# A change to a kernel

A Trainium2 kernel in raw Bass. Each change is traced through the code before it is run; then its result is given, and at the end why.

## The inputs

The reference program's inputs, by name, type and shape:

~~~text
x: float32 [8, 512, 1024]
cond_2048: float32 [8, 1024]
L0_cond_Wq: float32 [16, 512, 32]
L0_cond_Wk: float32 [16, 512, 32]
L0_cond_Wv: float32 [16, 512, 32]
L0_cond_Wo: float32 [512, 512]
L1_cond_coupling: float32 [1024, 1024]
L1_cond_bias: float32 [1024]
~~~

## The kernel

This version passes the check below. Parts that the changes do not touch are left out, as marked.

~~~python
import concourse.bass as bass
from concourse import mybir
from contextlib import ExitStack
import struct
F32 = mybir.dt.float32
F16 = mybir.dt.float16
I32 = mybir.dt.int32
ALU = mybir.AluOpType
ACT = mybir.ActivationFunctionType
AX = mybir.AxisListType
P = 128
B = 8
T = 512
N = 1024
NC = N // P
KT = T // P
DK = 32
VROW = 2 * DK
COLS = NC * B
BANK = 512
NBANK = 8
HALVES = N // BANK
TILES = BANK // P
MASKED = -1e30
DT, EPS, ALPHA, BETA, CLAMP = 0.01, 0.08, 0.7, 0.8, 20.0
SHIFT = ALPHA / BETA
STAGES = 4
STEPS = T
RISE = DT / 2 * EPS
STEP = [DT / 2, DT / 2, DT, DT / 6]
THIRD = 5592405 / 2 ** 24
G1 = [1 - BETA * RISE, 1.0, 0.0]
G2 = [1 - BETA * RISE * G1[0], -BETA * RISE * G1[1], 1.0]
G3 = [1 - 2 * BETA * RISE * G2[0], -2 * BETA * RISE * G2[1], -2 * BETA * RISE * G2[2]]
P_SUM = [(k == 0) + 2 * G1[k] + 2 * G2[k] + G3[k] for k in range(3)]
Q_SUM = [-DT * RISE * G2[0], 1 - DT * RISE * G2[1], 2 - DT * RISE * G2[2]]
def single(x):
    return struct.unpack("f", struct.pack("f", x))[0]
CURVE = single(-STEP[3] / 3)
OFFSET = single((STEP[3] + THIRD) / CURVE)
Q_STEP = [single(THIRD * Q_SUM[1]), single(Q_SUM[2] / Q_SUM[1])]
Q_KEPT = 1 - THIRD - Q_STEP[0] * Q_STEP[1] - (CURVE * OFFSET - STEP[3] - THIRD)
P_ALL = 1 + P_SUM[2]
CHUNKS = [(0, 3), (3, 8)]
NCH = len(CHUNKS)
ORDER = [(0, 0), (0, 1), (1, 0), (1, 1)]
PARTS = 2
FIRST, REST = range(PARTS)
SQ = 32
STRIPS = P // SQ
ROWS = PARTS * B
PE_STAGES = 2
UNROLLED = 2
TANH_EXP = 12
TANH_SCALE = 2.0 ** TANH_EXP
COUP_EXP = 14
UNIT_EXP = TANH_EXP + COUP_EXP
FORECASTS = [1.0, 1.5, 2.0]
DRIVE_LOADS = 8
MATRICES = 4
FILLED = MATRICES + 8
STORE_STEPS = 32
def build(nc, x, x_pt, cond, cond_p, wq, wk, wv, wo, coupling_t, bias_p, out_pt):
    ctx = ExitStack()
    with ctx:
        def sb(name, shape, dt=F32):
            return ctx.enter_context(nc.sbuf_tensor(name, shape, dt))
        def sem(name):
            return ctx.enter_context(nc.semaphore(name))
# ... lines 70 to 74 left out
        xb = sb("xb", [P, KT, N])
# ... lines 76 to 105 left out
        def state():
            first = next(states)
            return xb_cols[:, first:first + COLS]
# ... lines 109 to 111 left out
        bounds = units[:, 8:12]
        q_st = [state() for s in range(STAGES)]
# ... lines 114 to 117 left out
        cubic = state()
        base = state()
        z = state()
        z2 = state()
        z3 = state()
        z_first_part = state()
# ... lines 124 to 127 left out
        p_st = state()
        p_raw = state()
        bias_b = state()
        drive_b = [state() for k in range(2)]
        drive_p = state()
        g0 = state()
        y = state()
        y_less = state()
        q_share = state()
        rise = state()
        q_sum = [state() for k in range(3)]
        p_sum = [state() for k in range(4)]
        z_rest = state()
        ps = ctx.enter_context(nc.psum_tensor("ps", [P, NBANK, BANK], F32))
        score_ps = [ps[:, 0:2, :].rearrange("p a n -> p (a n)"), ps[:, 2:4, :].rearrange("p a n -> p (a n)")]
# ... lines 143 to 165 left out
        coup_low = sem("coup_low")
        setup = sem("setup")
        qkv_done = sem("qkv_done")
        q_ready = sem("q_ready")
# ... lines 170 to 183 left out
        out_done = sem("out_done")
        out_added = sem("out_added")
        product_done = [sem(f"product_done{j}") for j in range(NCH)]
        product_turned = [sem(f"product_turned{j}") for j in range(NCH)]
        q_next = [sem(f"q_next{j}") for j in range(NCH)]
        tanh_ready = [sem(f"tanh_ready{j}") for j in range(NCH)]
        first_ready = [sem(f"first_ready{j}") for j in range(NCH)]
        rest_ready = [sem(f"rest_ready{j}") for j in range(NCH)]
        start_ready = sem("start_ready")
        start_done = sem("start_done")
        start_turned = sem("start_turned")
        forecast_ready = sem("forecast_ready")
        hat_ready = sem("hat_ready")
        square_ready = sem("square_ready")
        cubic_ready = sem("cubic_ready")
        base_ready = sem("base_ready")
        z_ready = sem("z_ready")
        z_rest_ready = sem("z_rest_ready")
        p_ready = sem("p_ready")
        q_share_ready = sem("q_share_ready")
        clipped = sem("clipped")
        traced = sem("traced")
        drive_p_ready = sem("drive_p_ready")
        def cols(t, blocks):
            return t[:, B * blocks[0]:B * blocks[1]]
        def by_block(t, blocks):
            return cols(t, blocks).rearrange("p (c b) -> p c b", b=B)
        def product(stage, j):
            w = CHUNKS[j][1] - CHUNKS[j][0]
            return ps[:, NCH * (stage % 2) + j, 0:w * SQ]
        def turned_sum(j, part):
            return turned_sums[:, CHUNKS[j][0]:CHUNKS[j][1], B * part:B * (part + 1)]
        def first_sums():
            return turned_sums[:, :, B * FIRST:B * (FIRST + 1)]
        def all_blocks(t):
            return t.rearrange("p (c b) -> p c b", b=B)
        def tanh_part(parity, j, part):
            return tanh_parts[:, parity, CHUNKS[j][0]:CHUNKS[j][1], B * part:B * (part + 1)]
        def coup_stage(c):
            first = T - (NC - c) * N // COLS
            return steps[:, first:first + N // COLS, :].rearrange("p t c -> p (t c)")
        def coup_strip(c, g):
            return coup_stage(c).rearrange("p (c g i) -> p g c i", g=STRIPS, i=SQ)[:, g, :, :]
        def wait_if_any(engine, semaphore, count):
            if not (isinstance(count, int) and count == 0):
                engine.wait_ge(semaphore, count)
        block = ctx.enter_context(nc.Block())
        @block.sync
        def _(sp):
            for i, w in enumerate((wq, wk, wv)):
                sp.dma_start(w_qkv[:, :, DK * i:DK * (i + 1)],
                             w.rearrange("(c p) d -> p c d", p=P)).then_inc(consts_loaded, 16)
            sp.dma_start(cond_sb[:, :, :], cond_p).then_inc(consts_loaded, 16)
            sp.dma_start(bias_sb[:, :], bias_p).then_inc(consts_loaded, 16)
            def load(b):
                wait_if_any(sp, qkv_done, b)
                sp.dma_start(xb[:, :, :], x[bass.ds(b, 1), :, :].rearrange("o (c p) n -> p (o c) n", p=P))\
                  .then_inc(x_loaded, 16)
                wait_if_any(sp, k_ready, b)
                wait_if_any(sp, mask_row_ready, b)
                sp.dma_start(mask_bc[:, :], cond[bass.ds(b, 1), :].broadcast_to([DK + 1, N]))\
                  .then_inc(mask_loaded, 16)
            load(0)
            for c in range(NC):
                sp.dma_start(coup_stage(c), coupling_t[P * c:P * (c + 1), :]).then_inc(coup_loaded[c], 16)
            for i in range(DRIVE_LOADS):
                if i == DRIVE_LOADS - DRIVE_LOADS // 4:
                    sp.wait_ge(coup_high, NC)
                    sp.wait_ge(coup_low, NC)
                s = slice(i * T // DRIVE_LOADS, (i + 1) * T // DRIVE_LOADS)
                sp.dma_start(steps[:, s, :], x_pt[:, s, :]).then_inc(drive_loaded, 16)
            with sp.Fori(1, B) as b:
                load(b)
            with sp.Fori(0, T // STORE_STEPS) as i:
                sp.wait_ge(traced, i * STORE_STEPS + (1 + STORE_STEPS))
                sp.dma_start(out_pt[:, bass.ds(i * STORE_STEPS, STORE_STEPS), :],
                             steps[:, bass.ds(i * STORE_STEPS, STORE_STEPS), :]).then_inc(stored, 16)
            sp.wait_ge(stored, 16 * (T // STORE_STEPS))
        @block.gpsimd
        def _(pool):
            nc.gpsimd.memset(ident[:, :], 0.0).then_inc(pool_ready, 1)
            pool.wait_ge(pool_ready, 1)
            nc.gpsimd.memset(stack[:, :, :], 0.0).then_inc(pool_ready, 1)
            pool.wait_ge(pool_ready, 2)
            nc.gpsimd.affine_select(out=ident[:, :], in_=ident[:, :], compare_op=ALU.not_equal, fill=1.0,
                                    base=0, pattern=[[-1, P]], channel_multiplier=1).then_inc(pool_ready, 1)
            pool.wait_ge(pool_ready, 3)
            nc.gpsimd.affine_select(out=stack[:, :, :], in_=stack[:, :, :], compare_op=ALU.not_equal,
                                    fill=1.0, base=0, pattern=[[-DK, P // DK], [-1, DK]],
                                    channel_multiplier=1).then_inc(pool_ready, 1)
            fills = [(wo_sum[:, :], 0.0), (ones_row[:, :], 1.0), (head_t[:, :], 0.0),
                     (q_aug[:, :], 0.0), (k_aug[:, :], 0.0), (q_aug[DK:DK + 1, :], 1.0),
                     (drive[:, 0, :], 0.0), (drive[:, 1 + T:3 + T, :], 0.0)]
            for i, (buffer, value) in enumerate(fills):
                pool.wait_ge(pool_ready, 4 + i)
                nc.gpsimd.memset(buffer, value).then_inc(pool_ready, 1)
        @block.scalar
        def _(act):
            act.dma_start(probs[:, :, :].rearrange("p a (c n) -> p (a c) n", n=T),
                          wo.rearrange("(c p) n -> p c n", p=P)).then_inc(wo_loaded, 16)
            def copy_turned(b, t):
                act.wait_ge(turned[1], b * NC + (t + 1))
                q0 = P * (t % TILES)
                if t % TILES == 0:
                    wait_if_any(act, head_done, b * HALVES + t // TILES)
                nc.scalar.activation(probs_t[:, 4:8, q0:q0 + P],
                                     turn_ps[1].rearrange("p (k q) -> p k q", q=P), ACT.Copy)\
                  .then_inc(turned_copied[1], 1)
            def copy_q_v(b):
                act.wait_ge(qkv_done, b + 1)
                nc.scalar.activation(q_aug[0:DK, :], qkv_ps[0:DK, :], ACT.Copy).then_inc(q_ready, 1)
                nc.scalar.activation(v_t[:, :], qkv_ps[2 * DK:3 * DK, :], ACT.Copy).then_inc(v_copied, 1)
            def copy_head(b, half):
                act.wait_ge(head_done, b * HALVES + (half + 1))
                wait_if_any(act, out_done, b * NC + TILES * half)
                nc.scalar.activation(head_t[:, :], head_ps, ACT.Copy).then_inc(head_ready, 1)
            def attend(b, more):
                for t in range(NC):
                    act.wait_ge(max_ready, b * NC + (t + 1))
                    if t < 2:
                        wait_if_any(act, turned[1], b * NC)
                    else:
                        act.wait_ge(turned[1], b * NC + (t - 1))
                    nc.scalar.activation(probs[:, t % 2, :], score_ps[t % 2], ACT.Exp,
                                         bias=neg_max[:, t:t + 1],
# ... lines 309 to 316 left out
                copy_head(b, 1)
            act.wait_ge(pool_ready, FILLED)
            copy_q_v(0)
            act.wait_ge(scale_ready, 1)
            for c in range(NC):
                for g in range(STRIPS):
                    last = nc.scalar.activation(coup[:, c, 0, g, :, :], coup_strip(c, g), ACT.Copy,
                                                scale=coup_scale[:, 0:1])
                last.then_inc(coup_high, 1)
            attend(0, True)
            with act.Fori(1, B - 1) as b:
                attend(b, True)
            attend(B - 1, False)
            def tanh(q, j, count):
                act.wait_ge(q_next[j], count)
                nc.scalar.activation(cols(tanh_sb, CHUNKS[j]), cols(q, CHUNKS[j]), ACT.Tanh, scale=unit_of[1.0])\
                  .then_inc(tanh_ready[j], 1)
            def first_part_as_now(parity, j, count):
                act.wait_ge(tanh_ready[j], count)
                nc.scalar.activation(tanh_part(parity, j, FIRST), by_block(tanh_sb, CHUNKS[j]), ACT.Copy,
                                     scale=TANH_SCALE).then_inc(first_ready[j], 1)
            def first_part_from_forecast(parity, factor, forecasts, made):
                act.wait_ge(forecast_ready, forecasts)
                nc.scalar.activation(tanh_hat[:, :], forecast[:, :], ACT.Tanh, scale=unit_of[factor])\
                  .then_inc(hat_ready, 1)
                act.wait_ge(hat_ready, forecasts)
                act.wait_ge(rest_ready[NCH - 1], made)
                for j in range(NCH):
                    nc.scalar.activation(tanh_part(parity, j, FIRST), by_block(tanh_hat, CHUNKS[j]), ACT.Copy,
                                         scale=TANH_SCALE).then_inc(first_ready[j], 1)
            unit_of = {}
            act.wait_ge(unit_ready, 1)
            for i, factor in enumerate(FORECASTS):
                unit_of[factor] = act.alloc_register(f"unit{i}")
                act.load(unit_of[factor], unit[0:1, i:i + 1].bitcast(I32))
            for j in range(NCH):
                tanh(q_st[0], j, 1)
            for j in range(NCH):
                act.wait_ge(tanh_ready[j], 1)
                nc.scalar.activation(tanh_part(1, j, FIRST), by_block(tanh_sb, CHUNKS[j]), ACT.Copy,
                                     scale=TANH_SCALE).then_inc(start_ready, 1)
            for j in range(NCH):
                first_part_as_now(0, j, 1)
            nc.scalar.activation(square[:, :], q_st[0][:, :], ACT.Square, scale=unit_of[1.0]).then_inc(square_ready, 1)
            with act.Fori(1, 1 + STAGES * STEPS, STAGES * UNROLLED) as now:
                for u in range(STAGES * UNROLLED):
                    s = u % STAGES
                    following = (s + 1) % STAGES
                    parity = following % 2
                    made = act.snap(now + 1)
                    q = q_st[following] if following else q_raw
                    for j in range(NCH):
                        tanh(q, j, made)
                        if following % 2 == 1:
                            first_part_as_now(parity, j, made)
                    if following == 0:
                        act.wait_ge(clipped, act.snap(now >> 2))
                    nc.scalar.activation(square[:, :], q_st[following][:, :], ACT.Square, scale=unit_of[1.0]).then_inc(square_ready, 1)
                    if following % 2 == 1:
                        first_part_from_forecast(1 - parity, 2.0 if following == 1 else 1.5, act.snap(made >> 1), made)
                    if s == 0:
                        nc.scalar.activation(q_share[:, :], q_st[0][:, :], ACT.Copy, scale=Q_KEPT)\
                          .then_inc(q_share_ready, STAGES)
                    now = made
        @block.tensor
        def _(pe):
# ... lines 383 to 389 left out
            def scores(b, t):
                if t == 1:
                    wait_if_any(pe, probs_ready, b * NC)
                if t >= 2:
                    pe.wait_ge(probs_ready, b * NC + (t - 1))
                for h in range(HALVES):
                    last = nc.tensor.matmul(score_ps[t % 2][:, BANK * h:BANK * (h + 1)],
                                            q_aug[:, P * t:P * (t + 1)], k_aug[:, BANK * h:BANK * (h + 1)],
                                            start=True, stop=True)
                last.then_inc(scores_done, 1)
# ... lines 400 to 426 left out
            def output(b, t):
                pe.wait_ge(head_ready, b * HALVES + (t // TILES + 1))
                if t % TILES >= 2:
                    pe.wait_ge(out_added, b * NC + (t - 1))
                q0 = P * (t % TILES)
                nc.tensor.matmul(out_ps[t % 2], head_t[:, q0:q0 + P], wo_sum[:, :], start=True, stop=True)\
                  .then_inc(out_done, 1)
            def project(b):
                pe.wait_ge(x_loaded, b * 16 + 16)
                if not isinstance(b, int) or b > 0:
                    pe.wait_ge(probs_ready, b * NC - 1)
                for h in range(HALVES):
                    for c in range(KT):
                        last = nc.tensor.matmul(qkv_ps[0:3 * DK, BANK * h:BANK * (h + 1)], w_qkv[:, c, :],
                                                xb[:, c, BANK * h:BANK * (h + 1)],
                                                start=(c == 0), stop=(c == KT - 1))
                last.then_inc(qkv_done, 1)
# ... lines 444 to 479 left out
            attend(0, True)
            with pe.Fori(1, B - 1) as b:
                attend(b, True)
            attend(B - 1, False)
            def products(s, kj, j, begins, ends):
                n0, n1 = CHUNKS[j]
                for k in range(*CHUNKS[kj]):
                    for part in range(PARTS):
                        for g in range(STRIPS):
                            last = nc.tensor.matmul(
                                product(s, j)[SQ * g:SQ * g + ROWS, :],
                                tanh_parts[:, s % 2, k, :],
                                coup[:, k, part, g, n0:n1, :].rearrange("p c i -> p (c i)"),
                                start=begins and k == CHUNKS[kj][0] and part == 0,
                                stop=ends and k == CHUNKS[kj][1] - 1 and part == PARTS - 1,
                                tile_position=(0, SQ * g), skip_group_check=True)
                return last
            pe.wait_ge(start_ready, NCH + 1)
            for kj, j in ORDER:
                last = products(1, kj, j, kj == 0, kj == NCH - 1)
            last.then_inc(start_done, 1)
            with pe.Fori(1, 1 + STAGES * STEPS, PE_STAGES) as now:
                for s in range(PE_STAGES):
                    seen = [False] * NCH
                    left = [NCH] * NCH
                    for place, (kj, j) in enumerate(ORDER):
                        if not seen[kj]:
                            pe.wait_ge(first_ready[kj], now)
                            pe.wait_ge(rest_ready[kj], now)
                            seen[kj] = True
                        left[j] -= 1
                        last = products(s, kj, j, left[j] == NCH - 1, left[j] == 0)
                        if left[j] == 0:
                            last.then_inc(product_done[j], 1)
                        if place == len(ORDER) // 2:
                            after = pe.snap(now + 1)
                    now = after
        @block.vector
        def _(dve):
            V = nc.vector
            def axpy(out, a, factor, c, op1=ALU.add):
                return V.scalar_tensor_tensor(out=out, in0=a, scalar=factor, in1=c, op0=ALU.mult, op1=op1)
            dve.wait_ge(pool_ready, MATRICES)
            for g in range(STRIPS):
# ... lines 524 to 528 left out
            def row_max(b, t):
                dve.wait_ge(scores_done, b * NC + (t + 1))
                V.tensor_reduce(neg_max[:, t:t + 1], score_ps[t % 2], AX.X, ALU.max, negate=True)\
                 .then_inc(max_ready, 1)
            def copy_turned_low(b, t):
                dve.wait_ge(turned[0], b * NC + (t + 1))
                q0 = P * (t % TILES)
                if t % TILES == 0:
                    wait_if_any(dve, head_done, b * HALVES + t // TILES)
                V.tensor_copy(probs_t[:, 0:4, q0:q0 + P], turn_ps[0].rearrange("p (k q) -> p k q", q=P))\
                 .then_inc(turned_copied[0], 1)
            def scale_rows(b, half):
                r = slice(TILES * half, TILES * (half + 1))
                dve.wait_ge(probs_ready, b * NC + TILES * (half + 1))
                V.reciprocal(inv_sum[:, r], row_sum[:, r]).then_inc(inv_ready, 1)
                dve.wait_ge(inv_ready, b * HALVES + (half + 1))
                V.tensor_tensor(row_scale[:, r].rearrange("p (c o) -> p c o", o=1),
                                inv_sum[:, r].rearrange("p (c o) -> p c o", o=1),
                                cond_sb[:, r, bass.ds(b, 1)], ALU.mult).then_inc(row_scale_ready, 1)
            def add_output(b, t):
                dve.wait_ge(out_done, b * NC + (t + 1))
                dve.wait_ge(row_scale_ready, b * HALVES + (t // TILES + 1))
                column = steps[:, :, bass.ds(b + B * t, 1)].rearrange("p t o -> p (t o)")
                axpy(column, out_ps[t % 2], row_scale[:, t:t + 1], column).then_inc(out_added, 1)
            dve.wait_ge(consts_loaded, 16 * 5)
            dve.wait_ge(pool_ready, FILLED)
            def scale_k(b):
                dve.wait_ge(qkv_done, b + 1)
                dve.wait_ge(mask_loaded, b * 16 + 16)
                axpy(k_aug[0:DK, :], qkv_ps[DK:2 * DK, :], DK ** -0.5, mask_bc[0:DK, :], ALU.mult)\
                    .then_inc(k_ready, 1)
                V.tensor_scalar(k_aug[DK:DK + 1, :], mask_bc[DK:DK + 1, :], -MASKED, MASKED, ALU.mult, ALU.add)\
                 .then_inc(mask_row_ready, 1)
# ... lines 562 to 588 left out
            dve.wait_ge(maxes_ready, 1)
            V.tensor_reduce(all_max[:, :], col_max[:, :], AX.X, ALU.max).then_inc(maxes_ready, 1)
            scale_k(0)
            dve.wait_ge(max_turned, 1)
            V.tensor_reduce(top[:, :], small_ps[0:1, 0:P], AX.X, ALU.max).then_inc(top_ready, 1)
            dve.wait_ge(max_spread, 1)
            V.tensor_scalar(all_max[:, :], small_ps[:, 0:1], 2.0 ** -64, 2.0 ** 100, ALU.max, ALU.min)\
             .then_inc(setup, 1)
            dve.wait_ge(setup, 1)
            V.tensor_scalar(power[:, :].bitcast(I32), all_max[:, :].bitcast(I32), 0x7f800000, None,
                            ALU.bitwise_and).then_inc(setup, 1)
            dve.wait_ge(setup, 2)
            V.reciprocal(inv_power[:, :], power[:, :]).then_inc(setup, 1)
            dve.wait_ge(setup, 3)
            V.tensor_scalar(coup_scale[:, :], inv_power[:, :], 2.0 ** COUP_EXP, None, ALU.mult)\
             .then_inc(scale_ready, 1)
            dve.wait_ge(scale_ready, 1)
            for c in range(NC):
                dve.wait_ge(coup_high, c + 1)
                for g in range(STRIPS):
                    last = V.scalar_tensor_tensor(out=coup[:, c, 1, g, :, :], in0=coup_strip(c, g),
                                                  scalar=coup_scale[:, 0:1], in1=coup[:, c, 0, g, :, :],
                                                  op0=ALU.mult, op1=ALU.subtract)
                last.then_inc(coup_low, 1)
            attend(0, True)
            with dve.Fori(1, B - 1) as b:
                attend(b, True)
            attend(B - 1, False)
            for i, factor in enumerate(FORECASTS):
                last = V.tensor_scalar(unit[:, i:i + 1], power[:, :], factor * 2.0 ** -UNIT_EXP, None, ALU.mult)
            last.then_inc(unit_ready, 1)
            last = V.tensor_scalar(inv_unit[:, :], inv_power[:, :], 2.0 ** UNIT_EXP, None, ALU.mult)
            for i, bound in enumerate([-CLAMP, CLAMP, -CLAMP - SHIFT, CLAMP - SHIFT]):
                last = V.tensor_scalar(bounds[:, i:i + 1], inv_power[:, :], 2.0 ** UNIT_EXP, single(bound),
                                       ALU.mult, ALU.mult)
            last.then_inc(setup, 1)
            V.memset(ps[:, 0:2 * NCH, :].rearrange("p a n -> p (a n)"), 0.0)
            V.memset(tanh_parts[:, 1, :, B * REST:B * (REST + 1)], 0.0).then_inc(start_ready, 1)
            dve.wait_ge(setup, 4)
            V.tensor_scalar(q_st[0][:, :], cond_sb[:, :, :].rearrange("p c b -> p (c b)"), inv_unit[:, 0:1], None,
                            ALU.mult)
            V.tensor_scalar(p_st[:, :], cond_sb[:, :, :].rearrange("p c b -> p (c b)"), -SHIFT, inv_unit[:, 0:1],
                            ALU.add, ALU.mult)
            V.memset(z[:, :], 0.0).then_inc(setup, 1)
            dve.wait_ge(setup, 5)
            for c in range(NC):
                last = V.tensor_scalar(cols(y, (c, c + 1)), cols(z, (c, c + 1)), bias_sb[:, c:c + 1],
                                       -SHIFT, ALU.add, ALU.add)
            last.then_inc(setup, 1)
            dve.wait_ge(setup, 6)
            for j in range(NCH):
                V.engine_nop().then_inc(q_next[j], 1)
            V.tensor_scalar(bias_b[:, :], y[:, :], inv_unit[:, 0:1], None, ALU.mult).then_inc(setup, 1)
            dve.wait_ge(setup, 7)
            axpy(drive_b[1][:, :], steps[:, 1, :], inv_unit[:, 0:1], bias_b[:, :])
            axpy(drive_b[0][:, :], steps[:, 0, :], inv_unit[:, 0:1], bias_b[:, :]).then_inc(setup, 1)
            dve.wait_ge(setup, 8)
            V.tensor_tensor(drive_p[:, :], drive_b[0][:, :], p_st[:, :], ALU.subtract).then_inc(setup, 1)
            def turn_product(s, j, now):
                dve.wait_ge(product_done[j], now)
                V.transpose(turned_sums[:, CHUNKS[j][0]:CHUNKS[j][1], :].rearrange("p c r -> p (c r)"),
                            product(s, j)).then_inc(product_turned[j], 1)
            def q_of(s, j, now):
                if j == 0:
                    dve.wait_ge(base_ready, now)
                dve.wait_ge(product_turned[j], now)
                out = q_st[s + 1] if s + 1 < STAGES else q_raw
                axpy(by_block(out, CHUNKS[j]), turned_sum(j, REST), STEP[s],
                     by_block(base, CHUNKS[j])).then_inc(q_next[j], 1)
            def rest_of(parity, j, made):
                dve.wait_ge(tanh_ready[j], made)
                axpy(tanh_part(parity, j, REST), by_block(tanh_sb, CHUNKS[j]), TANH_SCALE,
                     tanh_part(1 - parity, j, FIRST), ALU.subtract).then_inc(rest_ready[j], 1)
            def cubic_of(stage, made):
                dve.wait_ge(square_ready, made)
                V.scalar_tensor_tensor(out=cubic[:, :], in0=square[:, :], scalar=-3.0 if stage < 3 else OFFSET,
                                       in1=q_st[stage][:, :], op0=ALU.add, op1=ALU.mult)\
                 .then_inc(cubic_ready, 1)
            def base_of(stage, made):
                dve.wait_ge(cubic_ready, made)
                axpy(base[:, :], cubic[:, :], -STEP[stage] / 3 if stage < 3 else CURVE, z_first_part[:, :]).then_inc(base_ready, 1)
            def with_first_part(stage, out, z_of_stage):
                return axpy(all_blocks(out), first_sums(), STEP[stage], all_blocks(z_of_stage))
            def z_of_first(now=None):
                if now is not None:
                    dve.wait_ge(drive_p_ready, now)
                return axpy(z[:, :], drive_p[:, :], DT / 2, q_st[0][:, :])
            def z_of_second():
                axpy(z2[:, :], g0[:, :], -DT / 2 * RISE, z[:, :])
            def y_of():
                axpy(y[:, :], drive_p[:, :], DT, q_st[0][:, :])
            def y_less_g0():
                axpy(y_less[:, :], g0[:, :], -DT * RISE * G1[0], y[:, :])
            def z_of_third():
                axpy(z3[:, :], rise[:, :], -DT * RISE * G1[1], y_less[:, :])
            def rise_of_first():
                V.tensor_tensor(rise[:, :], q_st[1][:, :], q_st[0][:, :], ALU.subtract)
            def q_sum_g0():
                axpy(q_sum[0][:, :], g0[:, :], Q_SUM[0] / (DT / 2), drive_p[:, :])
            def q_sum_r1():
                axpy(q_sum[1][:, :], q_sum[0][:, :], DT / 2 / Q_SUM[1], rise[:, :])
            def q_sum_r2():
                axpy(q_sum[2][:, :], q_st[2][:, :], Q_STEP[1], q_sum[1][:, :])
            def z_without_last(now):
                dve.wait_ge(q_share_ready, now)
                axpy(z_rest[:, :], q_sum[2][:, :], Q_STEP[0], q_share[:, :]).then_inc(z_rest_ready, STAGES)
            def forecast_third(made):
                dve.wait_ge(q_next[NCH - 1], made)
                axpy(forecast[:, :], q_st[0][:, :], -0.5, q_st[1][:, :]).then_inc(forecast_ready, 1)
            def drive_step_of(now_at):
                V.tensor_tensor(drive_step[:, :], drive_b[1 - now_at][:, :], drive_b[now_at][:, :], ALU.subtract)
            def less_q_of():
                axpy(less_q[:, :], drive_step[:, :], DT, q_st[0][:, :], ALU.subtract)
            def forecast_first(made):
                dve.wait_ge(q_next[NCH - 1], made)
                axpy(forecast[:, :], less_q[:, :], 1 / 3, q_st[3][:, :]).then_inc(forecast_ready, 1)
            def g0_of():
                axpy(g0[:, :], p_st[:, :], -BETA, q_st[0][:, :])
            def p_sum_g0():
                axpy(p_sum[0][:, :], g0[:, :], P_SUM[0] / P_ALL, q_st[0][:, :], ALU.subtract)
            def p_sum_r1():
                axpy(p_sum[1][:, :], rise[:, :], P_SUM[1] / P_ALL, p_sum[0][:, :])
            def p_sum_q2():
                axpy(p_sum[2][:, :], q_st[2][:, :], P_SUM[2] / P_ALL, p_sum[1][:, :])
            def p_sum_q3():
                axpy(p_sum[3][:, :], q_st[3][:, :], 1 / P_ALL, p_sum[2][:, :])
            def p_next():
                axpy(p_raw[:, :], p_sum[3][:, :], DT / 6 * EPS * P_ALL, p_st[:, :])
            def clip_p():
                V.tensor_scalar(p_st[:, :], p_raw[:, :], bounds[:, 2:3], bounds[:, 3:4], ALU.max, ALU.min)\
                 .then_inc(p_ready, STAGES)
            def look_ahead(into, at):
                axpy(drive_b[into][:, :], drive_cols[:, bass.ds(at, COLS)], inv_unit[:, 0:1], bias_b[:, :])
            def drive_less_p(now_at, now):
                dve.wait_ge(p_ready, now)
                V.tensor_tensor(drive_p[:, :], drive_b[now_at][:, :], p_st[:, :], ALU.subtract)\
                 .then_inc(drive_p_ready, STAGES)
            def clip_q(made):
                dve.wait_ge(q_next[NCH - 1], made)
                V.tensor_scalar(q_st[0][:, :], q_raw[:, :], bounds[:, 0:1], bounds[:, 1:2], ALU.max, ALU.min)\
                 .then_inc(clipped, 1)
            def trace(at):
                at = drive_cols[:, bass.ds(at, COLS)]
                axpy(at, q_st[0][:, :], unit[:, 0:1], at).then_inc(traced, 1)
            dve.wait_ge(setup, 9)
            z_of_first().then_inc(setup, 1)
            for j in range(NCH):
                dve.wait_ge(start_ready, NCH + 1)
                rest_of(0, j, 1)
            cubic_of(0, 1)
            dve.wait_ge(start_done, 1)
            for j in range(NCH):
                last = V.transpose(turned_sums[:, CHUNKS[j][0]:CHUNKS[j][1], :].rearrange("p c r -> p (c r)"),
                                   product(1, j))
            last.then_inc(start_turned, 1)
            dve.wait_ge(setup, 10)
            dve.wait_ge(start_turned, 1)
            with_first_part(0, z_first_part, z).then_inc(setup, 1)
            dve.wait_ge(setup, 11)
            base_of(0, 1)
            g0_of()
            def stage(s, now_at, now):
                following = (s + 1) % STAGES
                parity = following % 2
                made = after(now)
                turn_product(s, 0, now)
                if s == 0:
                    y_of()
                if s == 1:
                    p_sum_g0()
                if s == 2:
                    q_sum_r2()
                if s == 3:
                    look_ahead(now_at, (now + 2 * STAGES) * (COLS // STAGES))
                q_of(s, 0, now)
                if s == 0:
                    z_of_second()
                if s == 1:
                    z_of_third()
                if s == 2:
                    p_sum_q2()
                if s == 3:
                    p_next()
                turn_product(s, 1, now)
                rest_of(parity, 0, made)
                q_of(s, 1, now)
                if s == 0:
                    q_sum_g0()
                    y_less_g0()
                if s == 1:
                    q_sum_r1()
                    drive_step_of(now_at)
                if s == 2:
                    z_without_last(now)
                    trace((now - 3) * (COLS // STAGES))
                if s == 3:
                    clip_p()
                    clip_q(made)
                    drive_less_p(1 - now_at, now)
                rest_of(parity, 1, made)
                if s == 0:
                    forecast_third(made)
                    with_first_part(1, z_first_part, z2)
                    cubic_of(1, made)
                    rise_of_first()
                    base_of(1, made)
                if s == 1:
                    with_first_part(2, z_first_part, z3)
                    cubic_of(2, made)
                    p_sum_r1()
                    base_of(2, made)
                    less_q_of()
                if s == 2:
                    forecast_first(made)
                    dve.wait_ge(z_rest_ready, now)
                    with_first_part(3, z_first_part, z_rest)
                    cubic_of(3, made)
                    p_sum_q3()
                    base_of(3, made)
                if s == 3:
                    z_of_first(now).then_inc(z_ready, STAGES)
                    g0_of()
                    dve.wait_ge(z_ready, now)
                    with_first_part(0, z_first_part, z)
                    cubic_of(0, made)
                    base_of(0, made)
                return made
            def after(now):
                return now + 1 if isinstance(now, int) else dve.snap(now + 1)
            def steps_until(now):
                return now // STAGES if isinstance(now, int) else dve.snap(now >> 2)
            order = [((u + 1) % STAGES, (u + 1) // STAGES % 2) for u in range(STAGES * UNROLLED)]
            stage(0, 0, 1)
            with dve.Fori(2, 2 + STAGES * (STEPS - UNROLLED), STAGES * UNROLLED) as now:
                for s, now_at in order:
                    now = stage(s, now_at, now)
            now = 2 + STAGES * (STEPS - UNROLLED)
            for s, now_at in order[:-1]:
                now = stage(s, now_at, now)
            trace(STEPS * COLS)
def kernel(x, cond_2048, L0_cond_Wq, L0_cond_Wk, L0_cond_Wv, L0_cond_Wo, L1_cond_coupling, L1_cond_bias):
    import numpy as np
    import concourse.bacc as bacc
    from concourse.bass_utils import run_bass_kernel_spmd
    x, cond, coupling, bias = (np.asarray(a) for a in (x, cond_2048, L1_cond_coupling, L1_cond_bias))
    arrays = {
        "x": x,
        "x_pt": x.reshape(B, T, NC, P).transpose(3, 1, 2, 0).reshape(P, T, COLS),
        "cond": cond,
        "cond_p": cond.reshape(B, NC, P).transpose(2, 1, 0),
        "wq": np.asarray(L0_cond_Wq)[1],
        "wk": np.asarray(L0_cond_Wk)[1],
        "wv": np.asarray(L0_cond_Wv)[1],
        "wo": np.asarray(L0_cond_Wo),
        "coupling_t": coupling.T,
        "bias_p": bias.reshape(NC, P).T,
    }
    arrays = {k: np.ascontiguousarray(a) for k, a in arrays.items()}
    nc = bacc.Bacc("TRN2", target_bir_lowering=False, num_devices=1,
                   dynamic_dma_scratch_size=1024)
    args = [nc.dram_tensor(f"in_{k}", a.shape, mybir.dt.from_np(a.dtype), kind="ExternalInput").ap()
            for k, a in arrays.items()]
    out = nc.dram_tensor("out_pt", (P, T, COLS), F32, kind="ExternalOutput").ap()
    build(nc, *args, out)
    r = run_bass_kernel_spmd(nc, [{f"in_{k}": a for k, a in arrays.items()}], core_ids=[0])
    got = np.asarray(r.results[0]["out_pt"])
    return np.ascontiguousarray(got.reshape(P, T, NC, B).transpose(3, 1, 2, 0).reshape(B, T, N))
~~~

## The check

Each version is built for the chip and then run in the instruction-level simulator with its race detector on. The run must end, and the outputs must be finite and agree with the reference within bounds. A version can fail by a data race, a semaphore race, a deadlock, NaN or inf, wrong values, a read of memory that it has not written, or a refusal by the build. The simulator fills memory that was never written with NaN and refuses most reads of bytes that still belong to an earlier tile.

## Change 1, to the kernel above

~~~diff
--- before.py
+++ after.py
@@ -187,8 +187,7 @@
         product_turned = [sem(f"product_turned{j}") for j in range(NCH)]
         q_next = [sem(f"q_next{j}") for j in range(NCH)]
         tanh_ready = [sem(f"tanh_ready{j}") for j in range(NCH)]
-        first_ready = [sem(f"first_ready{j}") for j in range(NCH)]
-        rest_ready = [sem(f"rest_ready{j}") for j in range(NCH)]
+        parts_ready = [sem(f"parts_ready{j}") for j in range(NCH)]
         start_ready = sem("start_ready")
         start_done = sem("start_done")
         start_turned = sem("start_turned")
@@ -196,14 +195,11 @@
         hat_ready = sem("hat_ready")
         square_ready = sem("square_ready")
         cubic_ready = sem("cubic_ready")
-        base_ready = sem("base_ready")
+        q_share_ready = sem("q_share_ready")
         z_ready = sem("z_ready")
-        z_rest_ready = sem("z_rest_ready")
-        p_ready = sem("p_ready")
-        q_share_ready = sem("q_share_ready")
+        side_ready = sem("side_ready")
         clipped = sem("clipped")
         traced = sem("traced")
-        drive_p_ready = sem("drive_p_ready")
         def cols(t, blocks):
             return t[:, B * blocks[0]:B * blocks[1]]
         def by_block(t, blocks):
@@ -334,16 +330,16 @@
             def first_part_as_now(parity, j, count):
                 act.wait_ge(tanh_ready[j], count)
                 nc.scalar.activation(tanh_part(parity, j, FIRST), by_block(tanh_sb, CHUNKS[j]), ACT.Copy,
-                                     scale=TANH_SCALE).then_inc(first_ready[j], 1)
+                                     scale=TANH_SCALE).then_inc(parts_ready[j], 1)
             def first_part_from_forecast(parity, factor, forecasts, made):
                 act.wait_ge(forecast_ready, forecasts)
                 nc.scalar.activation(tanh_hat[:, :], forecast[:, :], ACT.Tanh, scale=unit_of[factor])\
                   .then_inc(hat_ready, 1)
                 act.wait_ge(hat_ready, forecasts)
-                act.wait_ge(rest_ready[NCH - 1], made)
+                act.wait_ge(parts_ready[NCH - 1], act.snap(made * PARTS))
                 for j in range(NCH):
                     nc.scalar.activation(tanh_part(parity, j, FIRST), by_block(tanh_hat, CHUNKS[j]), ACT.Copy,
-                                         scale=TANH_SCALE).then_inc(first_ready[j], 1)
+                                         scale=TANH_SCALE).then_inc(parts_ready[j], 1)
             unit_of = {}
             act.wait_ge(unit_ready, 1)
             for i, factor in enumerate(FORECASTS):
@@ -498,22 +494,21 @@
             for kj, j in ORDER:
                 last = products(1, kj, j, kj == 0, kj == NCH - 1)
             last.then_inc(start_done, 1)
-            with pe.Fori(1, 1 + STAGES * STEPS, PE_STAGES) as now:
+            with pe.Fori(PARTS, PARTS * (1 + STAGES * STEPS), PARTS * PE_STAGES) as parts:
                 for s in range(PE_STAGES):
                     seen = [False] * NCH
                     left = [NCH] * NCH
                     for place, (kj, j) in enumerate(ORDER):
                         if not seen[kj]:
-                            pe.wait_ge(first_ready[kj], now)
-                            pe.wait_ge(rest_ready[kj], now)
+                            pe.wait_ge(parts_ready[kj], parts)
                             seen[kj] = True
                         left[j] -= 1
                         last = products(s, kj, j, left[j] == NCH - 1, left[j] == 0)
                         if left[j] == 0:
                             last.then_inc(product_done[j], 1)
                         if place == len(ORDER) // 2:
-                            after = pe.snap(now + 1)
-                    now = after
+                            after = pe.snap(parts + PARTS)
+                    parts = after
         @block.vector
         def _(dve):
             V = nc.vector
@@ -649,8 +644,6 @@
                 V.transpose(turned_sums[:, CHUNKS[j][0]:CHUNKS[j][1], :].rearrange("p c r -> p (c r)"),
                             product(s, j)).then_inc(product_turned[j], 1)
             def q_of(s, j, now):
-                if j == 0:
-                    dve.wait_ge(base_ready, now)
                 dve.wait_ge(product_turned[j], now)
                 out = q_st[s + 1] if s + 1 < STAGES else q_raw
                 axpy(by_block(out, CHUNKS[j]), turned_sum(j, REST), STEP[s],
@@ -658,7 +651,7 @@
             def rest_of(parity, j, made):
                 dve.wait_ge(tanh_ready[j], made)
                 axpy(tanh_part(parity, j, REST), by_block(tanh_sb, CHUNKS[j]), TANH_SCALE,
-                     tanh_part(1 - parity, j, FIRST), ALU.subtract).then_inc(rest_ready[j], 1)
+                     tanh_part(1 - parity, j, FIRST), ALU.subtract).then_inc(parts_ready[j], 1)
             def cubic_of(stage, made):
                 dve.wait_ge(square_ready, made)
                 V.scalar_tensor_tensor(out=cubic[:, :], in0=square[:, :], scalar=-3.0 if stage < 3 else OFFSET,
@@ -666,21 +659,20 @@
                  .then_inc(cubic_ready, 1)
             def base_of(stage, made):
                 dve.wait_ge(cubic_ready, made)
-                axpy(base[:, :], cubic[:, :], -STEP[stage] / 3 if stage < 3 else CURVE, z_first_part[:, :]).then_inc(base_ready, 1)
-            def with_first_part(stage, out, z_of_stage):
+                axpy(base[:, :], cubic[:, :], -STEP[stage] / 3 if stage < 3 else CURVE, z_first_part[:, :])
+            def with_first_part(stage, out, z_of_stage, made):
+                dve.wait_ge(z_ready, made)
                 return axpy(all_blocks(out), first_sums(), STEP[stage], all_blocks(z_of_stage))
-            def z_of_first(now=None):
-                if now is not None:
-                    dve.wait_ge(drive_p_ready, now)
-                return axpy(z[:, :], drive_p[:, :], DT / 2, q_st[0][:, :])
+            def z_of_first():
+                return axpy(z[:, :], drive_p[:, :], DT / 2, q_st[0][:, :]).then_inc(z_ready, 1)
             def z_of_second():
-                axpy(z2[:, :], g0[:, :], -DT / 2 * RISE, z[:, :])
+                axpy(z2[:, :], g0[:, :], -DT / 2 * RISE, z[:, :]).then_inc(z_ready, 1)
             def y_of():
-                axpy(y[:, :], drive_p[:, :], DT, q_st[0][:, :])
+                axpy(y[:, :], drive_p[:, :], DT, q_st[0][:, :]).then_inc(side_ready, 1)
             def y_less_g0():
                 axpy(y_less[:, :], g0[:, :], -DT * RISE * G1[0], y[:, :])
             def z_of_third():
-                axpy(z3[:, :], rise[:, :], -DT * RISE * G1[1], y_less[:, :])
+                axpy(z3[:, :], rise[:, :], -DT * RISE * G1[1], y_less[:, :]).then_inc(z_ready, 1)
             def rise_of_first():
                 V.tensor_tensor(rise[:, :], q_st[1][:, :], q_st[0][:, :], ALU.subtract)
             def q_sum_g0():
@@ -688,10 +680,10 @@
             def q_sum_r1():
                 axpy(q_sum[1][:, :], q_sum[0][:, :], DT / 2 / Q_SUM[1], rise[:, :])
             def q_sum_r2():
-                axpy(q_sum[2][:, :], q_st[2][:, :], Q_STEP[1], q_sum[1][:, :])
+                axpy(q_sum[2][:, :], q_st[2][:, :], Q_STEP[1], q_sum[1][:, :]).then_inc(side_ready, 1)
             def z_without_last(now):
                 dve.wait_ge(q_share_ready, now)
-                axpy(z_rest[:, :], q_sum[2][:, :], Q_STEP[0], q_share[:, :]).then_inc(z_rest_ready, STAGES)
+                axpy(z_rest[:, :], q_sum[2][:, :], Q_STEP[0], q_share[:, :]).then_inc(z_ready, 1)
             def forecast_third(made):
                 dve.wait_ge(q_next[NCH - 1], made)
                 axpy(forecast[:, :], q_st[0][:, :], -0.5, q_st[1][:, :]).then_inc(forecast_ready, 1)
@@ -705,24 +697,24 @@
             def g0_of():
                 axpy(g0[:, :], p_st[:, :], -BETA, q_st[0][:, :])
             def p_sum_g0():
-                axpy(p_sum[0][:, :], g0[:, :], P_SUM[0] / P_ALL, q_st[0][:, :], ALU.subtract)
+                axpy(p_sum[0][:, :], g0[:, :], P_SUM[0] / P_ALL, q_st[0][:, :], ALU.subtract)\
+                 .then_inc(side_ready, 1)
             def p_sum_r1():
                 axpy(p_sum[1][:, :], rise[:, :], P_SUM[1] / P_ALL, p_sum[0][:, :])
             def p_sum_q2():
                 axpy(p_sum[2][:, :], q_st[2][:, :], P_SUM[2] / P_ALL, p_sum[1][:, :])
-            def p_sum_q3():
+            def p_sum_q3(made):
+                dve.wait_ge(q_next[NCH - 1], made)
                 axpy(p_sum[3][:, :], q_st[3][:, :], 1 / P_ALL, p_sum[2][:, :])
             def p_next():
-                axpy(p_raw[:, :], p_sum[3][:, :], DT / 6 * EPS * P_ALL, p_st[:, :])
-            def clip_p():
-                V.tensor_scalar(p_st[:, :], p_raw[:, :], bounds[:, 2:3], bounds[:, 3:4], ALU.max, ALU.min)\
-                 .then_inc(p_ready, STAGES)
+                axpy(p_raw[:, :], p_sum[3][:, :], DT / 6 * EPS * P_ALL, p_st[:, :]).then_inc(side_ready, 1)
+            def clip_p(now):
+                dve.wait_ge(side_ready, now)
+                V.tensor_scalar(p_st[:, :], p_raw[:, :], bounds[:, 2:3], bounds[:, 3:4], ALU.max, ALU.min)
             def look_ahead(into, at):
                 axpy(drive_b[into][:, :], drive_cols[:, bass.ds(at, COLS)], inv_unit[:, 0:1], bias_b[:, :])
-            def drive_less_p(now_at, now):
-                dve.wait_ge(p_ready, now)
-                V.tensor_tensor(drive_p[:, :], drive_b[now_at][:, :], p_st[:, :], ALU.subtract)\
-                 .then_inc(drive_p_ready, STAGES)
+            def drive_less_p(now_at):
+                V.tensor_tensor(drive_p[:, :], drive_b[now_at][:, :], p_st[:, :], ALU.subtract)
             def clip_q(made):
                 dve.wait_ge(q_next[NCH - 1], made)
                 V.tensor_scalar(q_st[0][:, :], q_raw[:, :], bounds[:, 0:1], bounds[:, 1:2], ALU.max, ALU.min)\
@@ -731,7 +723,7 @@
                 at = drive_cols[:, bass.ds(at, COLS)]
                 axpy(at, q_st[0][:, :], unit[:, 0:1], at).then_inc(traced, 1)
             dve.wait_ge(setup, 9)
-            z_of_first().then_inc(setup, 1)
+            z_of_first()
             for j in range(NCH):
                 dve.wait_ge(start_ready, NCH + 1)
                 rest_of(0, j, 1)
@@ -741,13 +733,12 @@
                 last = V.transpose(turned_sums[:, CHUNKS[j][0]:CHUNKS[j][1], :].rearrange("p c r -> p (c r)"),
                                    product(1, j))
             last.then_inc(start_turned, 1)
+            dve.wait_ge(start_turned, 1)
+            with_first_part(0, z_first_part, z, 1).then_inc(setup, 1)
             dve.wait_ge(setup, 10)
-            dve.wait_ge(start_turned, 1)
-            with_first_part(0, z_first_part, z).then_inc(setup, 1)
-            dve.wait_ge(setup, 11)
             base_of(0, 1)
             g0_of()
-            def stage(s, now_at, now):
+            def until_rest(s, now_at, now):
                 following = (s + 1) % STAGES
                 parity = following % 2
                 made = after(now)
@@ -759,7 +750,7 @@
                 if s == 2:
                     q_sum_r2()
                 if s == 3:
-                    look_ahead(now_at, (now + 2 * STAGES) * (COLS // STAGES))
+                    p_next()
                 q_of(s, 0, now)
                 if s == 0:
                     z_of_second()
@@ -768,7 +759,7 @@
                 if s == 2:
                     p_sum_q2()
                 if s == 3:
-                    p_next()
+                    clip_p(now)
                 turn_product(s, 1, now)
                 rest_of(parity, 0, made)
                 q_of(s, 1, now)
@@ -780,50 +771,54 @@
                     drive_step_of(now_at)
                 if s == 2:
                     z_without_last(now)
-                    trace((now - 3) * (COLS // STAGES))
+                    p_sum_q3(made)
                 if s == 3:
-                    clip_p()
+                    drive_less_p(1 - now_at)
                     clip_q(made)
-                    drive_less_p(1 - now_at, now)
                 rest_of(parity, 1, made)
+                return made
+            def after_rest(s, now_at, made):
                 if s == 0:
                     forecast_third(made)
-                    with_first_part(1, z_first_part, z2)
+                    with_first_part(1, z_first_part, z2, made)
                     cubic_of(1, made)
                     rise_of_first()
                     base_of(1, made)
                 if s == 1:
-                    with_first_part(2, z_first_part, z3)
+                    with_first_part(2, z_first_part, z3, made)
                     cubic_of(2, made)
                     p_sum_r1()
                     base_of(2, made)
                     less_q_of()
                 if s == 2:
                     forecast_first(made)
-                    dve.wait_ge(z_rest_ready, now)
-                    with_first_part(3, z_first_part, z_rest)
+                    with_first_part(3, z_first_part, z_rest, made)
                     cubic_of(3, made)
-                    p_sum_q3()
+                    trace((made - 4) * (COLS // STAGES))
                     base_of(3, made)
                 if s == 3:
-                    z_of_first(now).then_inc(z_ready, STAGES)
+                    cubic_of(0, made)
+                    z_of_first()
                     g0_of()
-                    dve.wait_ge(z_ready, now)
-                    with_first_part(0, z_first_part, z)
-                    cubic_of(0, made)
+                    with_first_part(0, z_first_part, z, made)
+                    look_ahead(now_at, (made - 1 + 2 * STAGES) * (COLS // STAGES))
                     base_of(0, made)
-                return made
             def after(now):
                 return now + 1 if isinstance(now, int) else dve.snap(now + 1)
-            def steps_until(now):
-                return now // STAGES if isinstance(now, int) else dve.snap(now >> 2)
-            order = [((u + 1) % STAGES, (u + 1) // STAGES % 2) for u in range(STAGES * UNROLLED)]
-            stage(0, 0, 1)
+            def stage(s, now_at, now):
+                made = until_rest(s, now_at, now)
+                after_rest(s, now_at, made)
+                return made
+            between = [((u + 1) % STAGES, (u + 1) // STAGES % 2) for u in range(STAGES * UNROLLED - 1)]
+            made = until_rest(0, 0, 1)
             with dve.Fori(2, 2 + STAGES * (STEPS - UNROLLED), STAGES * UNROLLED) as now:
-                for s, now_at in order:
+                after_rest(0, 0, now)
+                for s, now_at in between:
                     now = stage(s, now_at, now)
+                until_rest(0, 0, now)
             now = 2 + STAGES * (STEPS - UNROLLED)
-            for s, now_at in order[:-1]:
+            after_rest(0, 0, now)
+            for s, now_at in between:
                 now = stage(s, now_at, now)
             trace(STEPS * COLS)
 def kernel(x, cond_2048, L0_cond_Wq, L0_cond_Wk, L0_cond_Wv, L0_cond_Wo, L1_cond_coupling, L1_cond_bias):
~~~

### Trace

1. Hunks, in order.
 - `first_ready`, `rest_ready` become one `parts_ready[j]`.
 - `base_ready`, `z_rest_ready`, `p_ready`, `drive_p_ready` go; `side_ready` comes; `q_share_ready` moves.
 - ScalarE: both first-part writers increment `parts_ready[j]`; the forecast waits for `made * PARTS`.
 - TensorE: the loop counts `parts` by 2 and waits once per chunk.
 - VectorE helpers: `q_of` loses its wait; `with_first_part` waits on `z_ready`; the four z helpers increment `z_ready`; four helpers increment `side_ready`; `clip_p` waits on it; `drive_less_p` loses its wait; `p_sum_q3` gains one on `q_next[1]`.
 - Preamble: `z_of_first` leaves `setup`; the final setup wait is 10.
 - `stage` splits into `until_rest` and `after_rest`. `p_next`, `clip_p`, `drive_less_p`, `p_sum_q3`, `trace`, `look_ahead`, `cubic_of(0)` move. The Fori rotates.

2. `parts_ready` on TensorE. Can a wait for 2n be met by n+1 first parts and n−1 rest parts? Odd-numbered first parts after the first come from the forecast, which waits `act.wait_ge(parts_ready[NCH - 1], act.snap(made * PARTS))`. With made = 2, ScalarE itself has posted 2 on chunk 1, so 4 needs both rests; chunk 0's rest is earlier on VectorE. Even-numbered first parts need `tanh_ready[j]`, hence `q_next`, hence products n−1, which already waited for rest n−1. Rest n+1 needs tanh n+1, hence products n. So 2n means n and n, or more. No foreign mixture meets a wait.

3. TensorE loop count: range(2, 4098, 4) is 1024 trips of two stages, 2048 products. First waits are 2 and 4, the last 4096. `first_part_as_now(0, j, 1)` and `rest_of(0, j, 1)` supply the first 2. The counts agree.

4. `side_ready`: y (now=1), p_sum0 (2), q_sum2 (3), p_next (4), one per stage, all on VectorE. `clip_p(now)` at s=3 waits 4, 8, ..., 2048 directly after the matching `p_next`, with `q_of(3, 0)` between. It covers `p_raw`.

5. `z_ready`: preamble 1, wait 1. At now=1 z2 makes 2, made=2; z3 makes 3; z_rest makes 4; z at s=3 makes 5, made=5. Each wait finds exactly its z. The last value is 2049. `setup` goes 9, then 10 from the preamble `with_first_part`, then `wait_ge(setup, 10)`; no deadlock there.

6. The rotated loop. Preamble `until_rest(0, 0, 1)`; trip one has now=2: `after_rest(0, 0, 2)`, seven stages with now 2..8, then `until_rest(0, 0, 9)`. The next trip starts at 10. The last trip starts at 2034 and ends with `until_rest` at 2041; the tail starts at 2042 and its stages run 2042..2048. Parity of `now_at` stays 0 for three stages, then 1 for four. The column offsets `(made - 4) * 16` and `(made + 7) * 16` equal the old `(now - 3) * 16` and `(now + 8) * 16`. The last look-ahead begins at 514*64, whose row 514 is inside the filled `drive[:, 1 + T:3 + T, :]`.

7. Removed waits on one engine matter, since the Trainium skill, in its VectorE page, says the pipeline drain does not make a same-engine read after write safe: it measured stale data without a semaphore, and says one intervening op also removed it. So each read after write is checked here for a covering wait.
 - `base`: `q_of(s, 0)` waits `product_turned[0]`, posted by a transpose issued after `base_of` on the same in-order engine. Covered.
 - `p_st` into `drive_less_p`: `q_of(3, 1)` waits `product_turned[1]`, posted after `clip_p`. Covered.
 - `drive_p` and `q_st[0]` into `z_of_first`: `cubic_of(0, made)` now runs before it and waits `square_ready`; ScalarE posted that after `clipped`, which `clip_q` posts after `drive_less_p`. Covered.
 - `p_sum[3]` into `p_next`: written in s=2 before `cubic_of(3)`; `base_of(3)` waits the `cubic_ready` of that later instruction. Covered.
 - `p_sum[2]` into `p_sum_q3`: `q_of(2, 1)` waits on a transpose issued after `p_sum_q2`. Covered. `q_st[3]` has the new `q_next` wait.

8. `look_ahead` after the move writes `drive_b[now_at]`; the step's last reader of it, `drive_step_of`, is earlier, and its next reader is a step later, past transposes that are waited for. `trace` reads `q_st[0]`, unchanged until the next `clip_q`, which comes after. Both moves keep their data.

9. `z_first_part` into `base_of`. For s=0, 1, 2 the order is `with_first_part`, `cubic_of`, one other instruction, `base_of`. The `cubic_ready` wait in `base_of` is posted after the write of `z_first_part`, so it covers both inputs. For s=3 the order is now:
 - `cubic_of(0, made)`, which posts `cubic_ready`,
 - `z_of_first()`, which posts `z_ready`,
 - `g0_of()`,
 - `with_first_part(0, z_first_part, z, made)`, which waits `z_ready` and posts nothing,
 - `look_ahead(...)`, which neither waits nor posts,
 - `base_of(0, made)`, which waits `cubic_ready`.

 At now=4, made=5: `cubic_ready` reaches 5 before `with_first_part` is issued. Is any other wait between the write of `z_first_part` and its read? `look_ahead` has only the `axpy`; `base_of` has only `dve.wait_ge(cubic_ready, made)`. No semaphore posted at or after the write is waited on before the read. The same pattern recurs at every s=3.

10. Does `look_ahead` close it? On silicon the skill reports that one intervening op removed the stale read in its measurement; that is a timing observation, and the same page says the back end treats such a read as needing a semaphore. The printed passing code orders its step-loop reads by waits even with an instruction between: old s=3 placed `g0_of()` between `z_of_first` and `with_first_part` and still waited `z_ready`; the preamble `with_first_part` posts `setup` before `base_of`. The moved pair is thus an unordered write and read of `z_first_part`.

11. Remaining places. `tanh_parts` overwritten by the forecast: its `parts_ready` wait implies rest made, hence products made−1, the last readers of that buffer. `q_share` still posts 4 per step against waits of 3, 7, ... The attend code on all engines is partly left out and untouched by the diff.

12. Weighing: the merged counters hold by steps 2 to 5 and the rotation by step 6. The one open access is `z_first_part` at s=3, first met at now=4 on every schedule, because hoisting `cubic_of(0)` took the covering post away. A detector that asks for a semaphore on a same-engine read after write should report it as a data race before any values are compared. If an intervening instruction is accepted as enough, the version would pass.

Verdict before the run: it fails with a data race (chance of passing: 27 in 100).

### Result

The version failed with a data race.

~~~text
RaceCondition: Single-core race (core 0)
READ(xb) without proper synchronization with prior op WRITE(xb) which is DVE instruction #394, but this READ is only synchronized with DVE instructions through #392.
Prior Instruction I-2055 : DVE TensorScalarPtr wait:S[z_ready]>=R[DVE_tmp_2039] out=[dt.float32@xb_set+1152:[[4096, 128], [1, 64]]] in=[dt.float32@xb_set:[[4096, 128], [32, 8], [1, 8]], 0.005, dt.float32@xb_set+960:[[4096, 128], [1, 64]]] op0=AluOpType.mult reverse0=False op1=AluOpType.add reverse1=False apply_transpose=False is_tensor_scalar_addr=False is_scalar_tensor_tensor=True is_tensor_tensor_scan=False negate_second_output=False 
Current Instruction I-2066 : DVE TensorScalarPtr wait:S[cubic_ready]>=R[DVE_tmp_2039] out=[dt.float32@xb_set+896:[[4096, 128], [1, 64]]] in=[dt.float32@xb_set+832:[[4096, 128], [1, 64]], -0.0016666666666666668, dt.float32@xb_set+1152:[[4096, 128], [1, 64]]] op0=AluOpType.mult reverse0=False op1=AluOpType.add reverse1=False apply_transpose=False is_tensor_scalar_addr=False is_scalar_tensor_tensor=True is_tensor_tensor_scan=False negate_second_output=False 
~~~

## Trying a fix

Steps 9 and 10 found this fault. The message's WRITE is #394, `with_first_part` at offset 1152; its wait on `z_ready` reaches only #392, `z_of_first`. The READ is `base_of(0, made)`, whose `cubic_ready` was posted before #394, so it cannot cover `z_first_part`.

~~~diff
--- before.py
+++ after.py
@@ -798,8 +798,9 @@
                     base_of(3, made)
                 if s == 3:
-                    cubic_of(0, made)
+                    dve.wait_ge(square_ready, made)
                     z_of_first()
                     g0_of()
                     with_first_part(0, z_first_part, z, made)
+                    cubic_of(0, made)
                     look_ahead(now_at, (made - 1 + 2 * STAGES) * (COLS // STAGES))
                     base_of(0, made)
~~~

`cubic_of(0, made)` now posts after the write of `z_first_part`, so the wait in `base_of` covers it. The explicit `square_ready` wait still orders `drive_p` and `q_st[0]` before `z_of_first`, since ScalarE posts it after `clipped`. No count changes, and ScalarE posts the square without needing the cubic, so no cycle arises. What remains is a fault hidden past now=4, in the rotated loop or the merged counters; the recounts in steps 2 to 8 make that unlikely. Chance of passing: 90 in 100.

The patched version passed the check.

The pass confirms that posting `cubic_ready` after the write of `z_first_part` supplies the missing order, in the simulator; the patched version was not run on a chip. The patch cures the fault. It gives up only the hoist of `cubic_of(0, made)` above `z_of_first()`, while the merged counters and the rotated loop stay. A separate semaphore posted by `with_first_part` at `s == 3` and waited for before `base_of` would keep the hoist.

## Why change 1 failed

Program order alone does not order a VectorE read after a write; the message and the Trainium skill's VectorE page both say so. Before the change, `cubic_of(0, made)` followed the write, so its post covered it. In the cases that page measured, one intervening DVE op also removed the stale read, and `look_ahead` is such an op. A chip may therefore show no fault here, but neither version was run on one.

The trace in hindsight. Step 9 decided it, and it holds. The message names that pair, though not the trip, so now=4 in steps 9 and 12 stays a deduction.

The result settles step 10's doubt: the checker does not accept `look_ahead` in between as enough. The row bound in step 6 leans on `drive_cols`, whose definition is left out. Step 11 calls products made−1 the last readers of the buffer that the forecast overwrites. That is wrong: `rest_of(parity, j, made)` reads `tanh_part(1 - parity, j, FIRST)` after them. The same `parts_ready` wait covers that read too, so the step's conclusion stands. The counters of steps 2 to 5 recount correctly, and the patched version passed with them.

To carry over. When a producer is moved above another write on the same VectorE queue, check whether its semaphore also covered that write for a later reader; an instruction in between does not satisfy this race detector.
